# A change to a kernel

A Trainium2 kernel in raw Bass. Each change is traced through the code before it is run; then its result is given, and at the end why.

## The inputs

From the reference program:

~~~python
kernel_name = 'mk_conv_seq_d1_conv_nchw256_r4_8e952e'
~~~

The reference program's inputs, by name, type and shape:

~~~text
x: float32 [32, 64, 16, 16]
L0_conv_dw0_w: float32 [64, 1, 3, 3]
L0_conv_dw0_s: float32 [64]
L0_conv_dw0_b: float32 [64]
L0_conv_f0_w1: float32 [128, 64, 1, 1]
L0_conv_f0_s1: float32 [128]
L0_conv_f0_b1: float32 [128]
L0_conv_f0_w2: float32 [64, 128, 1, 1]
L0_conv_f0_s2: float32 [64]
L0_conv_f0_b2: float32 [64]
L0_conv_wq: float32 [64, 64]
L0_conv_wkv: float32 [128, 64]
L0_conv_pos: float32 [1, 49, 64]
L0_conv_scale_p: float32 [1, 1, 64]
L0_conv_dwc_w: float32 [16, 1, 5, 5]
L0_conv_dwc_b: float32 [16]
L0_conv_proj_w: float32 [64, 64]
L0_conv_proj_b: float32 [64]
L0_conv_dw1_w: float32 [64, 1, 3, 3]
L0_conv_dw1_s: float32 [64]
L0_conv_dw1_b: float32 [64]
L0_conv_f1_w1: float32 [128, 64, 1, 1]
L0_conv_f1_s1: float32 [128]
L0_conv_f1_b1: float32 [128]
L0_conv_f1_w2: float32 [64, 128, 1, 1]
L0_conv_f1_s2: float32 [64]
L0_conv_f1_b2: float32 [64]
~~~

## The kernel

This version passes the check below. Parts that the changes do not touch are left out, as marked.

~~~python
from contextlib import ExitStack
import numpy as np
import concourse.bass as bass
from concourse import mybir
F32 = mybir.dt.float32
ALU = mybir.AluOpType
ACT = mybir.ActivationFunctionType
AX_X = mybir.AxisListType.X
B, C, HW, HID = 32, 64, 16, 128
NH, HD, WR = 4, 16, 7
PX = HW * HW
NG = 8
GP = 2
GC = GP * PX
TOK = WR * HW
NT = 5
NS = 2 * NT
TC = 2 * C
GAP = PX + HW
RING = 3
# ... lines 21 to 24 left out
FIRST = [("eye3", 32), ("dw0w", 6), ("dw0s", 2), ("dw0b", 1), ("dw1w", 6), ("dw1s", 2), ("dw1b", 1),
         ("f0b1", 1), ("f0b2", 1), ("f1b1", 1), ("f1b2", 1), ("dwcb", 1), ("projb", 1), ("scale", C), ("pos", C)]
WEIGHTS = [("w1_0", 128), ("f0s1", 128), ("w2_0", C), ("f0s2", C), ("wqk", 128), ("wv", C),
           ("postok", 2 * C), ("proj", 128), ("w1_1", 128), ("f1s1", 128), ("w2_1", C), ("f1s2", C)]
def columns(table):
    at, out = 0, {}
    for name, n in table:
        out[name] = (at, at + n)
        at += n
    return out, at
CCOL, CTOT = columns(CONSTS)
FCOL, FTOT = columns(FIRST)
WCOL, WTOT = columns(WEIGHTS)
def shape_constants():
    c = np.zeros((128, CTOT), np.float32)
# ... lines 40 to 44 left out
    band_ok = tok < TOK
# ... lines 46 to 59 left out
    for row, padding in ((TOK, right), (0, below), (1, right | below)):
        put("pad_sum")[0:WR * WR, row] = padding
    put("mask_band")[TOK] = band_ok & (wx == 2)
# ... lines 63 to 65 left out
def window_matrix(w):
    t = np.zeros((TOK, HD, TOK), w.dtype)
# ... lines 68 to 75 left out
class Count:
    def __init__(self, sem):
        self.sem, self.n = sem, 0
    def mark(self, ins):
        ins.then_inc(self.sem, 1)
        self.n += 1
        return self.n
def window_block_kernel(nc, x, first, weights, consts, matrix, x3_out, out):
    x_v = x.rearrange("(g i) (e c) h w -> g c (i e) (h w)", i=2 * GP, e=2)
    out_v = out.rearrange("(g j a) c h w -> g (a c) j (h w)", j=GP, a=2)
    with ExitStack() as ctx:
        def sb(name, *shape, dt=F32):
            return ctx.enter_context(nc.sbuf_tensor(name, list(shape), dt))
        def sem(name):
            return ctx.enter_context(nc.semaphore(name))
# ... lines 91 to 97 stand in the diff
        def cc(name, p=128):
            a, b = CCOL[name]
            return cst[0:p, a:b]
        def ww(name, p=128):
            a, b = WCOL[name]
            return wts[0:p, a:b]
        def ff(name, p=128):
            a, b = FCOL[name]
            return fst[0:p, a:b]
        ident = cc("ident")
        xr = sb("xr", 96, RING, 2 * TILES, GAP)
        x3 = sb("x3", 128, 2, GP, GAP)
        x1 = sb("x1", 128, 2, GC)
        hid = sb("hid", 128, 2, 2, GC)
        x2 = sb("x2", 128, NG, GC)
        dwr = sb("dwr", 96, 2, 2, 3)
# ... lines 114 to 120 stand in the diff
        etile = sb("etile", 128, C)
        pose = sb("pose", 128, NS, C)
        kpad = sb("kpad", 49, 6, C)
        kpn = sb("kpn", 49, 4)
        tqk = sb("tqk", 128, 2, NS, TC)
        kraw = sb("kraw", 128, NS, C)
        sq = sb("sq", 128, NS, TC)
        t3 = sb("t3", 128, 2, NS, TC)
        s6 = sb("s6", 128, NS, TC)
        nrm = sb("nrm", 128, 4, 20)
        foc = sb("foc", 128, 2, 20)
        kf = sb("kf", 128, NS, C)
        vband = sb("vband", 128, NG, 8, C)
        vbot = sb("vbot", 128, NG, 2, C)
# ... lines 135 to 138 left out
        q2 = sb("q2", 128, NS, C)
        qt = sb("qt", 128, GP, PX)
        y = sb("y", 128, NG, GC)
        tband = sb("tband", TOK, HD, TOK)
        tbot = sb("tbot", 128, HD, 32)
        fmband = sb("fmband", TOK, NG * 8, C)
        fmbot = sb("fmbot", 128, NG * 2, C)
        f_in, w1_in, w2_in, c_in, t_in = sem("f_in"), sem("w1_in"), sem("w2_in"), sem("c_in"), sem("t_in")
        xr_in = [sem(f"xr_in{k}") for k in range(RING)]
# ... lines 148 to 154 stand in the diff
        kv_ps, kv_ready, ks_ps, prod_ready, q2_ready = sem("kv_ps"), sem("kv_ready"), sem("ks_ps"), sem("prod_ready"), sem("q2_ready")
        qt_ps, qt_ready, y_ps, y_ready = sem("qt_ps"), sem("qt_ready"), sem("y_ps"), sem("y_ready")
        fm_ps, fm_ready = sem("fm_ps"), sem("fm_ready")
        tp_ps, ysum_ready, pj_ps = sem("tp_ps"), sem("ysum_ready"), sem("pj_ps")
        stored = sem("stored")
        exp_ready, ln_ready, pad_root, warmed = sem("exp_ready"), sem("ln_ready"), sem("pad_root"), sem("warmed")
        pads_ps, projc_read = sem("pads_ps"), sem("projc_read")
        abs_ready, u_ready, taps_ready, ffn_ready = sem("abs_ready"), sem("u_ready"), sem("taps_ready"), sem("ffn_ready")
        qk_ready, pad_ratio, pads_focused = sem("qk_ready"), sem("pad_ratio"), sem("pads_focused")
        x3_stored = sem("x3_stored")
        dve_step, pads_taken = sem("dve_step"), sem("pads_taken")
        FM_SLOTS = {4: [0, 1, 2, 3, 4], 8: [5, 6, 7, 8, 9]}
        FM_BANK = [1, 2, 1, 2, 1, 1, 2, 1, 2, 1]
        FM_PARTS = [2, 0, 1, 3, 4, 0, 2, 3, 1, 4]
# ... lines 169 to 181 stand in the diff
            return bank(2 if g < NG - 1 else 4)
        def loads(m):
            return 48 * len(range(m % RING, m + 1, RING))
        block = ctx.enter_context(nc.Block())
        def taps_of(m, tile, dx):
            v = xr[:, m % RING, :, 0:PX]
            v = v.rearrange("p (j t) n -> p t j n", j=GP) if m < NG else v.rearrange("p (t j) n -> p t j n", j=GP)
# ... lines 189 to 191 left out
        def _(eng):
            eng.dma_start(fst[:, :], first).then_inc(f_in, 16)
            def load(m):
                if m >= RING:
                    eng.wait_ge(dw_ps, m - RING + 1)
                at = xr[:, m % RING, :, :]
                eng.dma_start(at[32:64, :, 0:PX], x_v[m]).then_inc(xr_in[m % RING], 16)
                eng.dma_start(at[0:32, :, HW:PX], x_v[m][:, :, 0:PX - HW]).then_inc(xr_in[m % RING], 16)
                eng.dma_start(at[64:96, :, 0:PX - HW], x_v[m][:, :, HW:PX]).then_inc(xr_in[m % RING], 16)
            def bounce(g):
                eng.wait_ge(x3_ready, g + 1)
                eng.dma_start(x3_out[g], x3[:, g % 2, :, :].rearrange("p j n -> p (j n)")).then_inc(x3_stored, 16)
            def spread(g):
                m = NG + g
                eng.wait_ge(x3_stored, 16 * (g + 1))
                eng.wait_ge(dw_ps, m - RING + 1)
                at = xr[:, m % RING, :, :].rearrange("p (t j) n -> p t (j n)", j=GP)
                n = GP * GAP
                src = x3_out[g].rearrange("(t c) n -> c t n", c=32)
                eng.dma_start(at[32:64], src).then_inc(xr_in[m % RING], 16)
                eng.dma_start(at[0:32, :, HW:n], src[:, :, 0:n - HW]).then_inc(xr_in[m % RING], 16)
                eng.dma_start(at[64:96, :, 0:n - HW], src[:, :, HW:n]).then_inc(xr_in[m % RING], 16)
            def store(g):
                eng.wait_ge(res_ready, NG + g + 1)
                eng.dma_start(out_v[g], y[:, g, :].rearrange("p (j n) -> p j n", j=GP)).then_inc(stored, 16)
            half = WCOL["f0s2"][1]
            load(0)
            eng.dma_start(wts[:, 0:half], weights[:, 0:half]).then_inc(w1_in, 16)
            load(1)
            eng.dma_start(wts[:, half:WTOT], weights[:, half:WTOT]).then_inc(w2_in, 16)
            for m in range(2, NG):
                load(m)
            for g in range(NG):
# ... lines 225 to 228 left out
            for g in range(3, NG):
                store(g)
            eng.wait_ge(stored, 16 * NG)
        @block.gpsimd
        def _(eng):
            eng.memset(x3[:, :, :, PX:GAP], 0.0).then_inc(zeroed, 1)
            eng.memset(wqk[:, :, :], 0.0).then_inc(zeroed, 1)
            eng.wait_ge(c_in, 16)
            def mask_band(g):
                eng.wait_ge(v_ready, 2 * (g + 1))
                if g >= 1:
                    eng.wait_ge(kv_ps, g)
                for w in range(3):
                    last = eng.tensor_scalar(vmb[:, w, :, :], vband[:, g, :, :], cc("win_band")[:, w:w + 1], 0.0,
                                             ALU.mult, ALU.add)
                last.then_inc(vm_ready, 1)
            def mask_bot(g):
                eng.wait_ge(v_ready, 2 * (g + 1))
                if g >= 1:
                    eng.wait_ge(kv_ps, g)
                for w in range(6):
                    last = eng.tensor_scalar(vmt[:, w, :, :], vbot[:, g, :, :], cc("win_bot")[:, w:w + 1], 0.0,
                                             ALU.mult, ALU.add)
                last.then_inc(vm_ready, 1)
            for g in range(NG):
# ... lines 254 to 256 left out
        def _(eng):
            def widened(m):
                s = m // NG
                eng.wait_ge(dw_ps, m + 1)
                if m >= 2:
                    eng.wait_ge(res_ready, m - 1)
                eng.activation(x1[:, m % 2, :], dw_bank(m), ACT.Identity, bias=ff(f"dw{s}b")).then_inc(x1_ready, 1)
            def hidden(m):
                s = m // NG
                for a in range(2):
                    eng.wait_ge(h_ps, 2 * m + a + 1)
                    if m >= 2 and a == 0:
                        eng.wait_ge(f_ps, m - 1)
# ... lines 270 to 280 stand in the diff
                if g >= 1:
                    eng.wait_ge(ratio_ready, g)
                eng.activation(sq[:, :, :], tqk[:, g % 2, :, :], ACT.Square).then_inc(sq_ready, 1)
            def sixth(g):
                eng.wait_ge(t3_ready, g + 1)
                if g >= 1:
                    eng.wait_ge(ratio_ready, g)
                eng.activation(s6[:, :, :], t3[:, g % 2, :, :], ACT.Square).then_inc(s6_ready, 1)
            def ratio(g):
                eng.wait_ge(ratio_ready, g + 1)
# ... lines 291 to 309 stand in the diff
                if part < 4:
                    src = bank(FM_BANK[c])[0:TOK].rearrange("p (d s h) -> p s d h", d=4, h=NH)
                    dst = fmband[:, 32 * half:32 * half + 32, 16 * part:16 * part + 16]
                else:
                    src = bank(FM_BANK[c]).rearrange("p (d s h) -> p s d h", d=HD, h=NH)
                    dst = fmbot[:, 8 * half:8 * half + 8, :]
                eng.activation(dst.rearrange("p s (d h) -> p s d h", h=NH), src, ACT.Copy).then_inc(fm_ready, 1)
# ... lines 317 to 323 left out
            widened(0)
            hidden(0)
            eng.wait_ge(pad_ratio, 1)
# ... lines 327 to 337 stand in the diff
            eng.dma_start(tband[:, :, :], matrix).then_inc(t_in, 16)
            eng.dma_start(tbot[32:64, :, :], matrix[0:32, :, 0:32]).then_inc(t_in, 16)
            eng.dma_start(tbot[96:128, :, :], matrix[0:32, :, 0:32]).then_inc(t_in, 16)
# ... lines 341 to 357 stand in the diff
            hidden(LAST + AHEAD)
            take_y(NG - 1)
            for m in range(LAST + AHEAD + 1, 2 * NG):
                widened(m)
                hidden(m)
        @block.tensor
        def _(eng):
            def conv(m):
                s = m // NG
# ... lines 367 to 382 stand in the diff
                    for tile in range(TILES):
                        dst = dw_bank(m)[32 * tile:32 * tile + 32].rearrange("p (r w) -> p r w", w=HW)
                        last = eng.matmul(dst[:, :, max(-dx, 0):HW - max(dx, 0)], dwst[:, s, tile % 2, dx + 1, :],
                                          taps_of(m, tile, dx), start=(dx == 0), stop=(dx == 1))
                last.then_inc(dw_ps, 1)
            def ffn1(m):
                s = m // NG
                eng.wait_ge(x1_ready, m + 1)
# ... lines 391 to 398 stand in the diff
                    eng.wait_ge(x3_ready, 7)
                for a in range(2):
                    p = slice(64 * a, 64 * a + 64)
                    eng.matmul(bank(P_H + a), w1t[p, s, :], x1[p, m % 2, :], start=True, stop=True).then_inc(h_ps, 1)
            def ffn2(m):
# ... lines 404 to 491 stand in the diff
                    last = eng.transpose(v[:, j, TOK * b:TOK * b + TOK], q2[0:TOK, 2 * t:2 * t + 2, :].rearrange("p s c -> p (s c)"), cc("ident", TOK)[:, 0:TOK])
                last.then_inc(qt_ps, 1)
# ... lines 494 to 499 stand in the diff
                            slot = (6 * j + 3 * wy + wx if wy < 2 else 12 + 3 * j + wx)
                            ry, rx = slice(WR * wy, min(WR * wy + WR, HW)), slice(WR * wx, min(WR * wx + WR, HW))
# ... lines 502 to 508 stand in the diff
            def window_conv(c):
                half, part = chunk(c)
                if c == 0:
                    eng.wait_ge(t_in, 48)
                same = [k for k in range(c) if FM_BANK[k] == FM_BANK[c]]
# ... lines 514 to 519 stand in the diff
                    for d in range(4):
                        dc = 4 * part + d
                        last = eng.matmul(out_ps[0:TOK, 128 * d:128 * d + 128], tband[:, dc, :],
                                          vband[0:TOK, gs, :, NH * dc:NH * dc + NH].rearrange("p g s h -> p (g s) h"),
                                          start=True, stop=True)
                else:
                    for dc in range(HD):
                        for p in (slice(32, 64), slice(96, 128)):
                            last = eng.matmul(out_ps[p, 32 * dc:32 * dc + 32], tbot[p, dc, :],
                                              vbot[p, gs, :, NH * dc:NH * dc + NH].rearrange("p g s h -> p (g s) h"),
                                              start=True, stop=True)
                last.then_inc(fm_ps, 1)
            def turn_fm(g):
                if g < 4:
                    eng.wait_ge(fm_ready, chunks_before(g + FM_FIRST))
                    eng.wait_ge(h_ready, 2 * (g + FM_FIRST + AHEAD))
                elif g == NG - 1:
                    eng.wait_ge(kv_ready, NG)
                else:
                    eng.wait_ge(fm_ready, 10)
                    eng.wait_ge(h_ready, 22)
                if g >= 1:
                    eng.wait_ge(ysum_ready, g)
                v = turn_bank(g).rearrange("p (j n) -> p j n", j=GP)
                eng.transpose(v[:, :, PX - 64:PX], fmbot[:, 2 * g:2 * g + 2, :].rearrange("p s c -> p (s c)"), ident)
                for t in range(4):
                    b, j = divmod(t, 2)
                    s = 8 * g + 2 * t
# ... lines 548 to 554 stand in the diff
                eng.matmul(project_bank(g), ww("proj"), y[:, g, :],
                           start=True, stop=True).then_inc(pj_ps, 1)
# ... lines 557 to 563 stand in the diff
            eng.wait_ge(ffn_ready, 1)
            ffn1(0)
            conv(1)
# ... lines 567 to 618 stand in the diff
                ffn1(m + 1)
            ffn2(2 * NG - 1)
        @block.vector
        def _(eng):
# ... lines 623 to 625 left out
            def spread_taps(s):
                link(eng.tensor_tensor(dwr[:, s, :, :], ff(f"dw{s}w", 96).rearrange("p (e x) -> p e x", e=2),
                                       ff(f"dw{s}s", 96).unsqueeze(2).broadcast_to([96, 2, 3]), ALU.mult))
                link(eng.tensor_scalar(dwr[32:64, s, :, 1], dwr[32:64, s, :, 1], 1.0, None, ALU.add))
                return eng.tensor_tensor(dwst[:, s, :, :, :].rearrange("p e x c -> p (e x) c"),
                                         ff("eye3", 96).unsqueeze(1).broadcast_to([96, 6, 32]),
                                         dwr[:, s, :, :].rearrange("p e x -> p (e x)").unsqueeze(2).broadcast_to([96, 6, 32]),
                                         ALU.mult)
            def residual(m):
                s, g = divmod(m, NG)
# ... lines 636 to 657 stand in the diff
                    eng.wait_ge(t3_ready, g - 1)
                    eng.wait_ge(sq_ready, g - 1)
                eng.scalar_tensor_tensor(tqk[:, g % 2, :, C:TC], kraw[:, :, :], 0.0,
                                         etile[:, :].unsqueeze(1).broadcast_to([128, NS, C]), ALU.max, ALU.add)\
                   .then_inc(tk_ready, 1)
            def cubes(g):
                eng.wait_ge(sq_ready, g + 1)
                eng.wait_ge(tk_ready, g + 1)
                eng.tensor_tensor(t3[:, g % 2, :, :], sq[:, :, :], tqk[:, g % 2, :, :], ALU.mult).then_inc(t3_ready, 1)
            def norm2(g):
                eng.wait_ge(sq_ready, g + 1)
                step.mark(eng.tensor_reduce(nrm[:, 0, :], sq[:, :, :].rearrange("p s (k c) -> p (s k) c", c=C), AX_X, ALU.add))
            def norm6(g):
                eng.wait_ge(s6_ready, g + 1)
                link(eng.tensor_reduce(nrm[:, 1, :], s6[:, :, :].rearrange("p s (k c) -> p (s k) c", c=C), AX_X, ALU.add))
                link(eng.reciprocal(nrm[:, 2, :], nrm[:, 1, :]))
                eng.tensor_tensor(nrm[:, 3, :], nrm[:, 0, :], nrm[:, 2, :], ALU.mult).then_inc(ratio_ready, 1)
            def ratio_of(g, qk, n):
                f = foc[:, g % 2, :].rearrange("p (s k) -> p s k", k=2)[:, :, qk]
                return f.unsqueeze(2).broadcast_to([128, NS, n])
            def k_focus(g):
# ... lines 679 to 681 left out
                f = ratio_of(g, 1, C)
                for p, slots in ((slice(0, TOK), slice(0, 8)), (slice(32, 64), slice(8, 10)), (slice(64, 128), slice(8, 10))):
                    last = eng.tensor_tensor(kf[p, slots, :], t3[p, g % 2, slots, C:TC], f[p, slots], ALU.mult)
# ... lines 685 to 691 stand in the diff
                eng.wait_ge(prod_ready, g + 1)
                step.mark(eng.tensor_reduce(den[:, 0, :], q2[:, :, :].rearrange("p s (h c) -> p (s h) c", c=HD), AX_X, ALU.add))
                step.sum = step.n
            def q_scale(g):
                eng.wait_ge(dve_step, step.sum)
                fq = ratio_of(g, 0, NH)
                def by_head(k):
                    return den[:, k, :].rearrange("p (s h) -> p s h", s=NS)
                link(eng.tensor_tensor(by_head(1), by_head(0), fq, ALU.mult))
                link(eng.tensor_scalar(den[:, 2, :], den[:, 1, :], EPS, None, ALU.add))
                link(eng.reciprocal(den[:, 3, :], den[:, 2, :]))
                step.mark(eng.tensor_tensor(by_head(4), by_head(3), fq, ALU.mult))
                step.den = step.n
            def q_final(g):
                eng.wait_ge(dve_step, step.den)
                if g >= 1:
                    eng.wait_ge(qt_ps, g)
                r = den[:, 4, :].unsqueeze(2).broadcast_to([128, NS * NH, HD])
                for a in range(2):
                    eng.tensor_tensor(q2[:, a:8:2, :].rearrange("p s (h c) -> p s h c", c=HD),
                                      t3[:, g % 2, 4 * a:4 * a + 4, 0:C].rearrange("p s (h c) -> p s h c", c=HD),
                                      r[:, 16 * a:16 * a + 16, :].rearrange("p (s h) c -> p s h c", h=NH), ALU.mult)
                eng.tensor_tensor(q2[:, 8:10, :].rearrange("p s (h c) -> p s h c", c=HD),
                                  t3[:, g % 2, 8:10, 0:C].rearrange("p s (h c) -> p s h c", c=HD),
                                  r[:, 32:40, :].rearrange("p (s h) c -> p s h c", h=NH), ALU.mult).then_inc(q2_ready, 1)
            def add_fm(g):
                eng.wait_ge(tp_ps, g + 1)
                eng.wait_ge(y_ready, g + 1)
                eng.tensor_tensor(y[:, g, :], y[:, g, :], turn_bank(g), ALU.add).then_inc(ysum_ready, 1)
            def attended(g):
                m = NG + g
# ... lines 723 to 725 left out
                elif g >= 2:
                    eng.wait_ge(x3_stored, 16 * (g - 1))
                eng.scalar_tensor_tensor(x3[:, g % 2, :, 0:PX], project_bank(g).rearrange("p (j n) -> p j n", j=GP),
                                         projc[:, 0:1], x2[:, g, :].rearrange("p (j n) -> p j n", j=GP),
                                         ALU.add, ALU.add).then_inc(x3_ready, 1)
            eng.memset(xr[0:32, :, :, 0:HW], 0.0).then_inc(xr_zero, 1)
            eng.memset(xr[64:96, :, :, PX - HW:PX], 0.0).then_inc(xr_zero, 1)
            def scale_ffn(s):
                eng.tensor_tensor(w1t[:, s, :], ww(f"w1_{s}"), ww(f"f{s}s1"), ALU.mult)
                eng.tensor_tensor(w2t[:, s, :], ww(f"w2_{s}"), ww(f"f{s}s2"), ALU.mult).then_inc(ffn_ready, 1)
            eng.wait_ge(f_in, 16)
            spread_taps(0).then_inc(taps_ready, 1)
            link(eng.tensor_scalar(sp[:, 4, :], ff("scale"), -1.0, None, ALU.mult))
            eng.tensor_tensor(sp[:, 0, :], ff("scale"), sp[:, 4, :], ALU.max).then_inc(abs_ready, 1)
            eng.wait_ge(exp_ready, 1)
            eng.tensor_scalar(sp[:, 2, :], sp[:, 1, :], 1.0, None, ALU.add).then_inc(u_ready, 1)
# ... lines 742 to 744 left out
            link(eng.tensor_tensor(sp[:, 5, :], sp[:, 5, :], sp[:, 6, :], ALU.add))
# ... lines 746 to 750 left out
            link(eng.tensor_tensor(sp[:, 6, :], sp[:, 3, :], sp[:, 6, :], ALU.add))
            link(eng.tensor_tensor(sp[:, 6, :], sp[:, 6, :], sp[:, 5, :], ALU.mult))
            link(eng.scalar_tensor_tensor(sp[:, 7, :], ff("scale"), 0.0, sp[:, 6, :], ALU.max, ALU.add))
            link(eng.reciprocal(inv[:, :], sp[:, 7, :]))
            link(eng.tensor_scalar(etile[:, :], inv[:, :], EPS, None, ALU.mult))
            link(eng.tensor_tensor(kpad[:, 0, :], ff("pos", 49), inv[0:49, :], ALU.mult))
            link(eng.tensor_scalar(kpad[:, 1, :], ff("pos", 49), 0.0, EPS, ALU.max, ALU.add))
            link(eng.tensor_tensor(kpad[:, 2, :], kpad[:, 1, :], inv[0:49, :], ALU.mult))
            link(eng.tensor_tensor(kpad[:, 3, :], kpad[:, 2, :], kpad[:, 2, :], ALU.mult))
            link(eng.tensor_reduce(kpn[:, 0:1], kpad[:, 3, :], AX_X, ALU.add))
            link(eng.tensor_tensor(kpad[:, 4, :], kpad[:, 2, :], kpad[:, 3, :], ALU.mult))
            link(eng.tensor_tensor(kpad[:, 3, :], kpad[:, 4, :], kpad[:, 4, :], ALU.mult))
            link(eng.tensor_reduce(kpn[:, 1:2], kpad[:, 3, :], AX_X, ALU.add))
            link(eng.reciprocal(kpn[:, 1:2], kpn[:, 1:2]))
            eng.tensor_tensor(kpn[:, 3:4], kpn[:, 0:1], kpn[:, 1:2], ALU.mult).then_inc(pad_ratio, 1)
            eng.wait_ge(warmed, 1)
# ... lines 767 to 773 stand in the diff
            for kind, slots in ((0, slice(0, 8)), (1, slice(8, 10))):
                n = slots.stop - slots.start
                link(eng.tensor_tensor(pose[:, slots, :], ww("postok")[:, C * kind:C * kind + C].unsqueeze(1).broadcast_to([128, n, C]),
                                       inv[:, :].unsqueeze(1).broadcast_to([128, n, C]), ALU.mult))
            eng.wait_ge(pad_root, 1)
# ... lines 779 to 800 stand in the diff
                    k_raw(g1)
                    q_t(g1)
# ... lines 803 to 822 stand in the diff
            q_scale(7)
            attended(4)
            q_final(7)
# ... lines 826 to 829 left out
            residual(11)
            add_fm(7)
            attended(7)
            for m in range(12, 2 * NG):
                residual(m)
def kernel(**inputs):
# ... lines 836 to 841 left out
    w, first = np.zeros((128, WTOT), dt), np.zeros((128, FTOT), dt)
# ... lines 843 to 849 left out
    for s in range(2):
# ... lines 851 to 854 left out
        put(f"f{s}b2", f[f"f{s}_b2"], 2)
# ... lines 856 to 860 left out
    put("dwcb", np.concatenate([f["dwc_b"][order[i] % HD:order[i] % HD + 1] for i in range(C)]), 2)
    put("projb", f["proj_b"], 2)
# ... lines 863 to 865 left out
    put("wqk", np.concatenate([f["wq"], f["wkv"][:C]]).T, 2)
    put("wv", f["wkv"][C:][order].T, 2)
    proj = np.zeros((2, C, 2, C), dt)
    for a in range(2):
        proj[a, :, a] = f["proj_w"][:, order].T
    put("proj", proj.reshape(128, 128))
# ... lines 872 to 875 left out
    x3_out = nc.dram_tensor("x3_out", (NG, 128, GP * GAP), F32, kind="Internal").ap()
# ... lines 877 to 879 left out
~~~

## The check

Each version is built for the chip and then run in the instruction-level simulator with its race detector on. The run must end, and the outputs must be finite and agree with the reference within bounds. A version can fail by a data race, a semaphore race, a deadlock, NaN or inf, wrong values, a read of memory that it has not written, or a refusal by the build. The simulator fills memory that was never written with NaN and refuses most reads of bytes that still belong to an earlier tile.

## Change 1, to the kernel above

~~~diff
--- before.py
+++ after.py
@@ -91,7 +91,7 @@
         ps = ctx.enter_context(nc.psum_tensor("ps", [128, 8 * 512], F32))
         def bank(k, n=1):
             return ps[:, 512 * k:512 * (k + n)]
-        P_DW, P_H, P_QK, P_V = 0, 1, 3, 6
+        P_DW, P_H, P_QKV, P_KS = 0, 1, 3, 6
         cst = sb("cst", 128, CTOT)
         wts = sb("wts", 128, WTOT)
         fst = sb("fst", 128, FTOT)
@@ -114,7 +114,7 @@
         dwst = sb("dwst", 96, 2, 2, 3, 32)
         w1t = sb("w1t", 128, 2, 128)
         w2t = sb("w2t", 128, 2, C)
-        wqk = sb("wqk_bd", 128, 4, C)
+        wqk = sb("wqkv_bd", 128, 6, C)
         projc = sb("projc", 128, 1)
         sp = sb("sp", 128, 8, C)
         inv = sb("inv", 128, C)
@@ -148,7 +148,7 @@
         zeroed, xr_zero = sem("zeroed"), sem("xr_zero")
         x3_ready, dw_ps, x1_ready = sem("x3_ready"), sem("dw_ps"), sem("x1_ready")
         h_ps, h_ready, f_ps, res_ready = sem("h_ps"), sem("h_ready"), sem("f_ps"), sem("res_ready")
-        qk_ps, v_ps, tq_ready, kraw_ready, tk_ready = sem("qk_ps"), sem("v_ps"), sem("tq_ready"), sem("kraw_ready"), sem("tk_ready")
+        qkv_ps, tq_ready, kraw_ready, tk_ready = sem("qkv_ps"), sem("tq_ready"), sem("kraw_ready"), sem("tk_ready")
         sq_ready, t3_ready, s6_ready = sem("sq_ready"), sem("t3_ready"), sem("s6_ready")
         ratio_ready, foc_ready, kf_ready = sem("ratio_ready"), sem("foc_ready"), sem("kf_ready")
         v_ready, vm_ready = sem("v_ready"), sem("vm_ready")
@@ -169,13 +169,17 @@
         LAST = NG + 1
         AHEAD = 2
         FM_FIRST = 5
-        DW_BANK = [0, 7] + [0] * 10 + [5, 6, 7, 0]
+        DW_BANK = [0, 3] + [0] * 10 + [5, 6, 7, 0]
         def chunk(c):
             return c // 5, FM_PARTS[c]
         def chunks_before(n):
             return sum(len(chunks) for slot, chunks in FM_SLOTS.items() if slot < n)
         def dw_bank(m):
             return bank(DW_BANK[m])
+        def ffn_bank(m):
+            return bank(DW_BANK[m] if m > 1 else 0)
+        def qkv():
+            return ps[:, 512 * P_QKV:512 * (P_QKV + 5)].rearrange("p (s n) -> p s n", s=NS)
         def turn_bank(g):
             return bank(1 if g < NG - 1 else 3)
         def project_bank(g):
@@ -270,11 +274,12 @@
                     eng.activation(hid[:, m % 2, a, :], bank(P_H + a), ACT.Relu,
                                    bias=ff(f"f{s}b1")).then_inc(h_ready, 1)
             def take_v(g):
-                eng.wait_ge(v_ps, g + 1)
-                src = ps[:, 512 * P_V:512 * P_V + 1024].rearrange("p (a n) -> p a n", a=2)
+                eng.wait_ge(kraw_ready, g + 1)
+                eng.wait_ge(tq_ready, g + 1)
+                src = qkv()[:, :, 2 * C:3 * C]
                 eng.activation(vband[:, g, :, :].rearrange("p (t a) c -> p a t c", a=2),
-                               src[:, :, 0:4 * C].rearrange("p a (t c) -> p a t c", c=C), ACT.Copy).then_inc(v_ready, 1)
-                eng.activation(vbot[:, g, :, :], src[:, :, 4 * C:5 * C], ACT.Copy).then_inc(v_ready, 1)
+                               src[:, 0:8, :].rearrange("p (a t) c -> p a t c", a=2), ACT.Copy).then_inc(v_ready, 1)
+                eng.activation(vbot[:, g, :, :], src[:, 8:10, :], ACT.Copy).then_inc(v_ready, 1)
             def squares(g):
                 eng.wait_ge(tq_ready, g + 1)
                 eng.wait_ge(tk_ready, g + 1)
@@ -291,19 +296,19 @@
                 eng.activation(foc[:, g % 2, :], nrm[:, 3, :], ACT.Sqrt).then_inc(foc_ready, 1)
             def take_qt(g):
                 eng.wait_ge(qt_ps, g + 1)
-                eng.activation(qt[:, :, :], bank(P_V).rearrange("p (j n) -> p j n", j=GP), ACT.Copy).then_inc(qt_ready, 1)
+                eng.activation(qt[:, :, :], bank(P_KS).rearrange("p (j n) -> p j n", j=GP), ACT.Copy).then_inc(qt_ready, 1)
             def take_kv(g):
                 eng.wait_ge(kv_ps, g + 1)
                 if g >= 1:
                     eng.wait_ge(y_ps, g)
-                src = ps[:, 512 * P_QK:512 * P_QK + 1536].rearrange("p (k n) -> p k n", k=3)[:, :, 0:384]
+                src = ps[:, 512 * P_QKV:512 * P_QKV + 1536].rearrange("p (k n) -> p k n", k=3)[:, :, 0:384]
                 for h in range(NH):
                     last = eng.activation(kv[:, :, :].rearrange("p (k s) c -> p k (s c)", k=3)[:, :, h:384:NH],
                                           src[:, :, h:384:NH], ACT.Copy, scale=cc("head_mask")[:, h:h + 1])
                 last.then_inc(kv_ready, 1)
             def take_y(g):
                 eng.wait_ge(y_ps, g + 1)
-                eng.activation(y[:, g, :], bank(P_V + 1), ACT.Copy).then_inc(y_ready, 1)
+                eng.activation(y[:, g, :], bank(0), ACT.Copy).then_inc(y_ready, 1)
             def take_fm(c):
                 eng.wait_ge(fm_ps, c + 1)
                 half, part = chunk(c)
@@ -327,11 +332,12 @@
             eng.activation(kpn[:, 2:3], kpn[:, 3:4], ACT.Sqrt).then_inc(pad_root, 1)
             widened(1)
             hidden(1)
+            take_v(0)
             squares(0)
             widened(2)
             sixth(0)
             hidden(2)
-            take_v(0)
+            take_v(1)
             ratio(0)
             widened(3)
             hidden(3)
@@ -341,17 +347,23 @@
             eng.wait_ge(c_in, 16)
             for n in range(2, LAST):
                 g1, g2 = n - 1, n - 2
+                if n > 2:
+                    take_v(g1)
                 squares(g1)
+                sixth(g1)
                 take_kv(g2)
                 widened(n + AHEAD)
-                sixth(g1)
-                take_v(g1)
-                hidden(n + AHEAD)
                 take_qt(g2)
-                ratio(g1)
-                for k in FM_SLOTS.get(n, []):
-                    take_fm(k)
-                take_y(g2)
+                if n in FM_SLOTS:
+                    for k in FM_SLOTS[n]:
+                        take_fm(k)
+                    ratio(g1)
+                    take_y(g2)
+                    hidden(n + AHEAD)
+                else:
+                    hidden(n + AHEAD)
+                    ratio(g1)
+                    take_y(g2)
             widened(LAST + AHEAD)
             take_kv(NG - 1)
             take_qt(NG - 1)
@@ -367,16 +379,14 @@
                 eng.wait_ge(xr_in[m % RING], loads(m))
                 if m == 0:
                     eng.wait_ge(xr_zero, 2)
-                elif m == 2:
-                    eng.wait_ge(res_ready, 1)
-                elif 2 < m < 12:
+                elif 2 <= m < 12:
                     eng.wait_ge(res_ready, m)
                 elif m == 12:
                     eng.wait_ge(kv_ready, NG)
                 elif m == 13:
                     eng.wait_ge(qt_ready, NG)
                 elif m == 14:
-                    eng.wait_ge(y_ready, NG)
+                    eng.wait_ge(prod_ready, NG)
                 elif m == 15:
                     eng.wait_ge(res_ready, 12)
                 for dx in (0, -1, 1):
@@ -391,8 +401,10 @@
                 if m >= 1:
                     eng.wait_ge(h_ready, 2 * m)
                 n = m - AHEAD
-                if n > min(FM_SLOTS):
-                    eng.wait_ge(fm_ready, chunks_before(n))
+                if m == 2:
+                    eng.wait_ge(pads_taken, 1)
+                if n >= min(FM_SLOTS):
+                    eng.wait_ge(fm_ready, chunks_before(n + 1))
                 if FM_FIRST <= n < LAST:
                     eng.wait_ge(x3_ready, n - FM_FIRST + 1)
                 elif n == LAST:
@@ -404,88 +416,69 @@
                 s = m // NG
                 for a in range(2):
                     eng.wait_ge(h_ready, 2 * m + a + 1)
-                    last = eng.matmul(dw_bank(m)[64 * a:64 * a + 64], w2t[:, s, :], hid[:, m % 2, a, :], start=True, stop=True)
+                    if m == 1 and a == 0:
+                        eng.wait_ge(res_ready, 1)
+                    if 4 <= m < 12 and a == 0:
+                        eng.wait_ge(y_ready, m - 3)
+                    last = eng.matmul(ffn_bank(m)[64 * a:64 * a + 64], w2t[:, s, :], hid[:, m % 2, a, :], start=True, stop=True)
                 last.then_inc(f_ps, 1)
-            def project_qk(g):
+            def project_qkv(g):
                 if g == 0:
                     eng.wait_ge(qk_ready, 1)
+                    eng.wait_ge(x1_ready, 2)
                 eng.wait_ge(res_ready, g + 1)
                 if g == 1:
                     eng.wait_ge(kraw_ready, 1)
                     eng.wait_ge(tq_ready, 1)
+                    eng.wait_ge(v_ready, 2)
                 if g >= 2:
                     eng.wait_ge(kv_ready, g - 1)
+                    eng.wait_ge(prod_ready, g - 1)
+                    eng.wait_ge(qt_ready, g - 1)
                 for t in range(4):
                     at = PX * (t % 2) + TOK * (t // 2)
                     for a in range(2):
                         p = slice(64 * a, 64 * a + 64)
-                        o = 512 * (P_QK + a) + TC * t
-                        eng.matmul(ps[:, o:o + TC], x2[p, g, at:at + 128], wqk[p, 2 * a:2 * a + 2, :],
-                                   start=True, stop=True)
+                        eng.matmul(qkv()[:, 4 * a + t, 0:3 * C], x2[p, g, at:at + 128],
+                                   wqk[p, 3 * a:3 * a + 3, :].rearrange("p s c -> p (s c)"), start=True, stop=True)
                 for j in range(GP):
-                    at, o = PX * j + PX - 64, 512 * (P_QK + 2)
-                    last = eng.matmul(ps[64 * j:64 * j + 64, o:o + 2 * TC], x2[:, g, at:at + 64],
+                    at = PX * j + PX - 64
+                    last = eng.matmul(qkv()[64 * j:64 * j + 64, 8:10, 0:3 * C], x2[:, g, at:at + 64],
                                       wqk[:, :, :].rearrange("p s c -> p (s c)"), start=True, stop=True)
-                last.then_inc(qk_ps, 1)
+                last.then_inc(qkv_ps, 1)
             def pad_sums():
                 eng.wait_ge(c_in, 16)
-                eng.wait_ge(v_ready, 2)
                 eng.wait_ge(pads_focused, 1)
-                eng.matmul(bank(7)[:, 447:448], ww("proj"), ff("dwcb"), start=True, stop=True)
-                eng.matmul(bank(7)[:, 448:512], cc("pad_sum", 49), kpad[:, 5, :], start=True, stop=True).then_inc(pads_ps, 1)
-            def project_v(g):
-                if g == 0:
-                    eng.wait_ge(res_ready, 2)
-                if g >= 1:
-                    eng.wait_ge(prod_ready, g)
-                for t in range(4):
-                    at = PX * (t % 2) + TOK * (t // 2)
-                    for a in range(2):
-                        p = slice(64 * a, 64 * a + 64)
-                        o = 512 * (P_V + a) + C * t
-                        eng.matmul(ps[:, o:o + C], x2[p, g, at:at + 128], ww("wv")[p], start=True, stop=True)
-                for j in range(GP):
-                    at = PX * j + PX - 64
-                    for a in range(2):
-                        p = slice(64 * a, 64 * a + 64)
-                        o = 512 * (P_V + a) + 4 * C
-                        last = eng.matmul(ps[64 * j:64 * j + 64, o:o + C], x2[p, g, at:at + 64], ww("wv")[p],
-                                          start=True, stop=True)
-                last.then_inc(v_ps, 1)
+                eng.wait_ge(h_ready, 3)
+                eng.matmul(bank(P_H)[:, 447:448], ww("proj"), ff("dwcb"), start=True, stop=True)
+                eng.matmul(bank(P_H)[:, 448:512], cc("pad_sum", 49), kpad[:, 5, :], start=True, stop=True).then_inc(pads_ps, 1)
             def key_value(g):
                 eng.wait_ge(kf_ready, g + 1)
                 eng.wait_ge(vm_ready, 2 * (g + 1))
                 if g + 1 < NG:
-                    eng.wait_ge(kraw_ready, g + 2)
-                    eng.wait_ge(tq_ready, g + 2)
+                    eng.wait_ge(v_ready, 2 * (g + 2))
                 for t in range(4):
                     b, j = divmod(t, 2)
                     for a in range(2):
-                        o = 512 * (P_QK + j) + 192 * b
+                        o = 512 * (P_QKV + j) + 192 * b
                         eng.matmul(ps[64 * a:64 * a + 64, o:o + 192], kf[:, 4 * a + t, :],
                                    vmb[:, :, 2 * t + a, :], start=True, stop=True)
                 for a in range(2):
-                    o = 512 * (P_QK + 2)
+                    o = 512 * (P_QKV + 2)
                     last = eng.matmul(ps[64 * a:64 * a + 64, o:o + 384], kf[:, 8 + a, :],
                                       vmt[:, :, a, :], start=True, stop=True)
                 last.then_inc(kv_ps, 1)
             def key_sum(g):
                 eng.wait_ge(kf_ready, g + 1)
-                eng.wait_ge(v_ready, 2 * (g + 1))
-                if g == 0:
-                    eng.wait_ge(projc_read, 1)
-                    eng.wait_ge(pads_taken, 1)
-                if g >= 1:
-                    eng.wait_ge(qt_ready, g)
-                    eng.wait_ge(y_ready, g)
-                o = 512 * P_V
+                eng.wait_ge(v_ready, 2 * min(g + 2, NG))
+                o = 512 * P_KS
                 eng.matmul(ps[:, o:o + 512], cc("mask_band"), kf[:, 0:8, :].rearrange("p s c -> p (s c)"), start=True, stop=True)
                 eng.matmul(ps[:, o + 512:o + 640], cc("mask_bot"), kf[:, 8:10, :].rearrange("p s c -> p (s c)"),
                            start=True, stop=True).then_inc(ks_ps, 1)
             def turn_q(g):
                 eng.wait_ge(q2_ready, g + 1)
                 eng.wait_ge(v_ready, 2 * min(g + 2, NG))
-                v = bank(P_V).rearrange("p (j n) -> p j n", j=GP)
+                v = bank(P_KS).rearrange("p (j n) -> p j n", j=GP)
                 eng.transpose(v[:, :, PX - 64:PX], q2[:, 8:10, :].rearrange("p s c -> p (s c)"), ident)
                 for t in range(4):
                     b, j = divmod(t, 2)
@@ -494,6 +487,7 @@
             def attend(g):
                 eng.wait_ge(kv_ready, g + 1)
                 eng.wait_ge(qt_ready, g + 1)
+                eng.wait_ge(x1_ready, g + 2 * AHEAD + 1)
                 for j in range(GP):
                     for wy in range(3):
                         for wx in range(3):
@@ -502,7 +496,7 @@
                             for a in range(2):
                                 p = slice(64 * a, 64 * a + 64)
                                 src = qt[p, j, :].rearrange("p (h w) -> p h w", w=HW)[:, ry, rx]
-                                dst = ps[p, 512 * (P_V + 1) + PX * j:512 * (P_V + 1) + PX * j + PX]
+                                dst = ps[p, PX * j:PX * j + PX]
                                 dst = dst.rearrange("p (h w) -> p h w", w=HW)[:, ry, rx]
                                 last = eng.matmul(dst, kv[p, slot, :], src, start=True, stop=True)
                 last.then_inc(y_ps, 1)
@@ -514,6 +508,7 @@
                 if same:
                     eng.wait_ge(fm_ready, same[-1] + 1)
                 eng.wait_ge(v_ready, 8 * (half + 1))
+                eng.wait_ge(h_ready, 2 * (4 * half + 4 + AHEAD))
                 gs = slice(4 * half, 4 * half + 4)
                 out_ps = bank(FM_BANK[c])
                 if part < 4:
@@ -548,7 +543,7 @@
                     last = eng.transpose(v[:, j, TOK * b:TOK * b + TOK],
                                          fmband[:, s:s + 2, :].rearrange("p s c -> p (s c)"), cc("ident", TOK)[:, 0:TOK])
                 last.then_inc(tp_ps, 1)
-            def project(g):
+            def project_out(g):
                 eng.wait_ge(ysum_ready, g + 1)
                 if g >= 1:
                     eng.wait_ge(x3_ready, g)
@@ -557,7 +552,7 @@
             eng.wait_ge(zeroed, 2)
             zeros = wqk[:, :, :].rearrange("p s c -> p (s c)")
             for k in range(7):
-                last = eng.matmul(bank(P_H + 1)[:, 0:256], zeros[:, 0:128], zeros, start=True, stop=True)
+                last = eng.matmul(bank(P_H + 1)[:, 0:256], zeros[:, 0:128], zeros[:, 0:256], start=True, stop=True)
             last.then_inc(warmed, 1)
             eng.wait_ge(taps_ready, 1)
             conv(0)
@@ -567,52 +562,56 @@
             ffn2(0)
             ffn1(1)
             eng.wait_ge(w2_in, 16)
-            project_qk(0)
+            project_qkv(0)
+            pad_sums()
             ffn2(1)
             conv(2)
-            project_qk(1)
             ffn1(2)
-            project_v(0)
+            project_qkv(1)
             ffn2(2)
-            pad_sums()
             conv(3)
             ffn1(3)
-            ffn2(3)
             for n in range(2, LAST):
                 g1, g2, c = n - 1, n - 2, n - FM_FIRST
                 if n > 2:
-                    project_qk(g1)
+                    project_qkv(g1)
+                    ffn2(n + AHEAD - 1)
                 if 0 <= c:
                     turn_fm(c)
                 key_sum(g2)
                 key_value(g2)
+                if n == 2:
+                    ffn2(3)
                 conv(n + AHEAD)
                 if 0 <= c:
-                    project(c)
-                project_v(g1)
-                ffn1(n + AHEAD)
+                    project_out(c)
                 turn_q(g2)
-                ffn2(n + AHEAD)
-                for k in FM_SLOTS.get(n, []):
-                    window_conv(k)
-                attend(g2)
+                if n in FM_SLOTS:
+                    for k in FM_SLOTS[n]:
+                        window_conv(k)
+                    attend(g2)
+                    ffn1(n + AHEAD)
+                else:
+                    ffn1(n + AHEAD)
+                    attend(g2)
+            ffn2(10)
             turn_fm(4)
             key_sum(7)
-            project(4)
+            project_out(4)
             conv(11)
             turn_fm(5)
             key_value(7)
-            project(5)
+            project_out(5)
             turn_fm(6)
             turn_q(7)
-            project(6)
+            project_out(6)
             ffn1(11)
             attend(7)
             conv(12)
             ffn2(11)
             turn_fm(7)
             ffn1(12)
-            project(7)
+            project_out(7)
             for m in range(12, 2 * NG - 1):
                 conv(m + 1)
                 ffn2(m)
@@ -636,22 +635,20 @@
                 eng.wait_ge(f_ps, m + 1)
                 eng.wait_ge(x1_ready, m + 1)
                 dst = x2[:, g, :] if s == 0 else y[:, g, :]
-                eng.scalar_tensor_tensor(dst, dw_bank(m), ff(f"f{s}b2"), x1[:, m % 2, :], ALU.add, ALU.add)\
+                eng.scalar_tensor_tensor(dst, ffn_bank(m), ff(f"f{s}b2"), x1[:, m % 2, :], ALU.add, ALU.add)\
                    .then_inc(res_ready, 1)
-            def qk_src():
-                return ps[:, 512 * P_QK:512 * P_QK + NS * TC].rearrange("p (s n) -> p s n", s=NS)
             def q_t(g):
-                eng.wait_ge(qk_ps, g + 1)
+                eng.wait_ge(qkv_ps, g + 1)
                 if g >= 2:
                     eng.wait_ge(t3_ready, g - 1)
-                eng.scalar_tensor_tensor(tqk[:, g % 2, :, 0:C], qk_src()[:, :, 0:C], 0.0,
+                eng.scalar_tensor_tensor(tqk[:, g % 2, :, 0:C], qkv()[:, :, 0:C], 0.0,
                                          etile[:, :].unsqueeze(1).broadcast_to([128, NS, C]), ALU.max, ALU.add)\
                    .then_inc(tq_ready, 1)
             def k_raw(g):
-                eng.wait_ge(qk_ps, g + 1)
+                eng.wait_ge(qkv_ps, g + 1)
                 if g >= 1:
                     eng.wait_ge(tk_ready, g)
-                eng.tensor_tensor(kraw[:, :, :], qk_src()[:, :, C:TC], pose[:, :, :], ALU.add).then_inc(kraw_ready, 1)
+                eng.tensor_tensor(kraw[:, :, :], qkv()[:, :, C:TC], pose[:, :, :], ALU.add).then_inc(kraw_ready, 1)
             def k_t(g):
                 eng.wait_ge(kraw_ready, g + 1)
                 if g >= 2:
@@ -685,7 +682,7 @@
                 last.then_inc(kf_ready, 1)
             def q_dot(g):
                 eng.wait_ge(ks_ps, g + 1)
-                o = 512 * P_V
+                o = 512 * P_KS
                 eng.tensor_tensor(q2[:, :, :], ps[:, o:o + NS * C].rearrange("p (s c) -> p s c", s=NS),
                                   t3[:, g % 2, :, 0:C], ALU.mult).then_inc(prod_ready, 1)
             def q_sum(g):
@@ -767,7 +764,8 @@
             eng.wait_ge(w2_in, 16)
             for a in range(2):
                 p = slice(64 * a, 64 * a + 64)
-                last = eng.tensor_tensor(wqk[p, 2 * a:2 * a + 2, :], ww("wqk")[p].rearrange("p (s c) -> p s c", s=2),
+                eng.tensor_copy(wqk[p, 3 * a + 2, :], ww("wv")[p])
+                last = eng.tensor_tensor(wqk[p, 3 * a:3 * a + 2, :], ww("wqk")[p].rearrange("p (s c) -> p s c", s=2),
                                          inv[p].unsqueeze(1).broadcast_to([64, 2, C]), ALU.mult)
             last.then_inc(qk_ready, 1)
             residual(0)
@@ -779,22 +777,21 @@
             eng.tensor_scalar(kpad[:, 5, :], kpad[:, 4, :], kpn[:, 2:3], None, ALU.mult).then_inc(pads_focused, 1)
             k_raw(0)
             q_t(0)
+            residual(1)
             k_t(0)
-            residual(1)
+            eng.wait_ge(pads_ps, 1)
+            eng.tensor_tensor(projc[:, :], bank(P_H)[:, 447:448], ff("projb"), ALU.add).then_inc(projc_read, 1)
+            eng.tensor_copy(kf[96:128, 0:8, :], bank(P_H)[96:128, 448:512].unsqueeze(1).broadcast_to([32, 8, C]))
+            eng.tensor_copy(kf[0:32, 8:10, :], bank(P_H)[0:32, 448:512].unsqueeze(1).broadcast_to([32, 2, C])).then_inc(pads_taken, 1)
             cubes(0)
             norm2(0)
+            residual(2)
             k_raw(1)
             q_t(1)
             k_t(1)
-            residual(2)
             norm6(0)
-            eng.wait_ge(pads_ps, 1)
-            eng.tensor_tensor(projc[:, :], bank(7)[:, 447:448], ff("projb"), ALU.add).then_inc(projc_read, 1)
-            eng.tensor_copy(kf[96:128, 0:8, :], bank(7)[96:128, 448:512].unsqueeze(1).broadcast_to([32, 8, C]))
-            eng.tensor_copy(kf[0:32, 8:10, :], bank(7)[0:32, 448:512].unsqueeze(1).broadcast_to([32, 2, C])).then_inc(pads_taken, 1)
             eng.wait_ge(pads_taken, 1)
             k_focus(0)
-            residual(3)
             for n in range(2, LAST):
                 g1, g2, c = n - 1, n - 2, n - FM_FIRST
                 if n > 2:
@@ -803,20 +800,24 @@
                     k_t(g1)
                 if 0 <= c:
                     add_fm(c)
+                if n > 2:
+                    residual(n + AHEAD - 1)
                 if n == 3:
                     spread_taps(1).then_inc(taps_ready, 1)
                     scale_ffn(1)
+                cubes(g1)
                 q_dot(g2)
                 q_sum(g2)
-                cubes(g1)
+                if n == 2:
+                    residual(3)
+                q_scale(g2)
+                q_final(g2)
                 if 0 <= c:
                     attended(c)
-                q_scale(g2)
-                q_final(g2)
                 norm2(g1)
                 norm6(g1)
                 k_focus(g1)
-                residual(n + AHEAD)
+            residual(10)
             add_fm(4)
             q_dot(7)
             q_sum(7)
~~~

### Trace

1. Hunks in order.
- P_QKV=3, P_KS=6: five banks 3–7 hold q, k and v in ten slots of 256 floats.
- `wqk` grows to 6 x C, one KiB wider (0.5 KiB growth).
- `qk_ps` and `v_ps` merge into `qkv_ps`.
- DW_BANK[1] becomes 3. `ffn_bank` puts m=1 into bank 0.
- `take_v` waits on kraw and tq. `take_qt` reads bank 6, `take_y` bank 0.
- The ACT order changes; in slots n=4 and 8, take_fm goes ahead of hidden.
- conv waits change: m=2 falls into the general case, m=14 uses prod_ready.
- ffn1 gains pads_taken and an earlier fm_ready. ffn2 gains res_ready and y_ready.
- pad_sums moves to bank 1. project_v goes, with its prod_ready and res_ready waits.
- key_value and key_sum wait on v_ready; key_sum loses projc_read, pads_taken, qt_ready and y_ready.
- attend writes bank 0 and waits on x1_ready. window_conv gains an h_ready wait.
- The PE order changes: window_conv now precedes ffn1(n+2). On DVE, attended(c) moves after q_final, and the pads move earlier.

2. The size of `wqk` corrected: 6*64*4 = 1536 bytes against 1024, so growth is 512 bytes. No space sum is needed.

3. Does the new projection cross a bank? Slot 4a+t starts at float 256*(4a+t) and holds 192. a=0 uses banks 3 and 4, a=1 uses 5 and 6. The two row tiles (partitions 0–63 and 64–127 of x2) therefore never share a bank. The tail writes slots 8 and 9, both in bank 7, 384 columns over the full K. Rows 0–63 of `wqk` fill slots 0–2 and rows 64–127 fill slots 3–5; the rest is zero from gpsimd's memset. The new tensor_copy follows `eng.wait_ge(warmed, 1)`, itself behind `zeroed`. Contents are right.

4. Early bank 0 and 3. conv(1) fills bank 3; widened(1) reads it; project_qkv(0) has `eng.wait_ge(x1_ready, 2)`. ffn2(1) writes bank 0 after res_ready 1, so residual(0) has read it. conv(2) waits res_ready 2. All ordered.

5. Pads in bank 1. ffn1(1) filled it; h_ready 3 means hidden(1), a=0, has read it. ffn1(2) waits pads_taken 1, which follows the projc read and both copies on DVE. Is there a cycle? pad_sums needs pads_focused, which DVE issues after residual(0) and pad_root; ACT gives pad_root after hidden(0). DVE then runs k_raw(0), q_t(0), and residual(1) needs ffn2(1), after pad_sums. No cycle.

6. qkv(1): waits kraw 1, tq 1 and v_ready 2, so all readers of banks 3–7 have finished. take_v waits for kraw and tq of the same g, so ACT and DVE never read those banks together. For g=2, `kv_ready` 1, `prod_ready` 1 and `qt_ready` 1 cover banks 3–5, 6–7 and 6.

7. Removed waits of key_sum. For g=0, v_ready 4 covers qkv(1). For g=7, bank 6 held qt(6); attend(6) on the same PE queue already waited qt_ready 7. y no longer lives in bank 7. key_value(7) overwrites kv(6), and attend(6) waited kv_ready 7.

8. Bank 0 in steady state, n=5: conv(7) writes after res_ready 7. widened(7) reads, x1_ready 8. attend(3) waits x1_ready 3+4+1=8. take_y(3) gives y_ready 4. ffn2(7) waits y_ready 4, and residual(7) precedes conv(8). At the end ffn2(10) waits y_ready 7, attend(7) waits x1_ready 12, ffn2(11) waits y_ready 8, conv(15) waits res_ready 12. conv(12), (13) and (14) use banks 5, 6 and 7 after kv_ready, qt_ready and prod_ready 8. Each reader is covered.

9. Cycle check, n=2: DVE does cubes(1), q_dot(0), residual(3); PE does key_sum(0), key_value(0), ffn2(3), conv(4). ffn2(3) needs h_ready 8 from the ACT prologue. n=4: window_conv(0..4) needs h_ready 12, hidden(5) of iteration 3; take_fm on ACT precedes hidden(6), matching ffn1(6) after window_conv. No cycle found.

10. Banks 1 and 2 around window_conv. At n=4, c=-1, so only the hidden layer used them, and h_ready 12 covers hidden(5). At n=8, c=3, and they also carry turn_fm(3) in bank 1 and project_out(3) in bank 2 (`return bank(2 if g < NG - 1 else 4)`).
PE order at n=8: project_qkv(7), ffn2(9), turn_fm(3), key_sum(6), key_value(6), conv(10), project_out(3), turn_q(6), window_conv(5..9), attend(6), ffn1(10).
Bank 1: project_out(3) waits ysum_ready 4, so add_fm(3) has read bank 1 before window_conv(5). Closed.
Bank 2: attended(3) on DVE reads `project_bank(3)` and raises x3_ready to 4. Who makes window_conv(6), with FM_BANK[6]=2, wait for that read?

11. The waits between project_out(3) and window_conv(6):
- turn_q(6): q2_ready 7 and v_ready 16.
- window_conv(5): fm_ready 5, v_ready 16, h_ready 2*(4+4+2)=20.
- window_conv(6): the latest earlier chunk in bank 2 is 3, so fm_ready 4; v_ready 16; h_ready 20.
q2_ready 7 comes from q_final(6). DVE order is now q_scale(6), q_final(6), then attended(3), so it proves nothing about attended(3). h_ready 20 is hidden(9) of ACT iteration 7; v_ready 16 is take_v(7). Neither depends on attended(3). The remaining x3_ready wait in project_out(3) is for 3, the previous group.
The wait that names x3_ready 4 is in ffn1(10), n=8: `eng.wait_ge(x3_ready, n - FM_FIRST + 1)`. Formerly ffn1(n+AHEAD) stood before window_conv; now it stands after it.

12. Is this only an unlikely timing? project_out(3) finishes, and attended(3) may start only behind q_final(6); turn_q(6) is released by that same q_final(6). PE then does five transposes and the four matmuls of window_conv(5) before touching bank 2, while DVE reads 512 columns of it. By the Trainium skill's PSUM page, a TensorE write and a VectorE read of one bank and quadrant at once is a collision. No semaphore separates them. window_conv(6), part 2, writes partitions below TOK, overlapping the read.

13. Weighing: projection layout, bank 0 rotation and pads close; no cycle appears. One fault remains, unordered on every schedule: PE overwrites bank 2 at n=8 with chunk 6 while attended(3) may still be reading project_out(3). The forecast is a data race on PSUM bank 2.

Verdict before the run: it fails with a data race (chance of passing: 6 in 100).

### Result

The version failed with a data race.

~~~text
PsumBankConflict: PSUM bank conflict (core 0): DVE READ(ps) and the earlier PE WRITE(ps) both use PSUM bank 2, partitions 0-31, and nothing orders them: the earlier instruction is PE instruction #676 and engine DVE is only synchronized with PE instructions through #663.
Prior Instruction I-1499 :  PE Matmult out=[dt.float32@ps_set+1408:[[4096, 112], [1, 128]]] in=[dt.float32@vband_set+2092:[[4096, 112], [64, 32], [1, 4]], dt.float32@tband_set+1232:[[1792, 112], [1, 112]]] start_tensor_calc=True stop_tensor_calc=True tile_size=(128, 128) tile_position=(0, 0)  update:S[fm_ps]++1
Current Instruction I-2261 : DVE TensorScalarPtr wait:S[x3_stored]>=32 out=[dt.float32@x3_set+544:[[1088, 128], [272, 2], [1, 256]]] in=[dt.float32@ps_set+1024:[[4096, 128], [1, 512]], dt.float32@projc_set:[[1, 128], [1, 1]], dt.float32@x2_set+1536:[[4096, 128], [1, 512]]] op0=AluOpType.add reverse0=False op1=AluOpType.add reverse1=False apply_transpose=False is_tensor_scalar_addr=False is_scalar_tensor_tensor=True is_tensor_tensor_scan=False negate_second_output=False  update:S[x3_ready]++1
~~~

## Trying a fix

Steps 10 to 13 found this fault. `ps_set+1408` with `tband_set+1232` (dc 11) is the last matmul of window_conv(6); `x2_set+1536` is attended(3), reading bank 2 from `ps_set+1024`. PE #676 follows the last synchronized #663. The second half must wait for x3_ready 4.

~~~diff
--- before.py
+++ after.py
@@ -510,4 +510,6 @@
                 eng.wait_ge(v_ready, 8 * (half + 1))
                 eng.wait_ge(h_ready, 2 * (4 * half + 4 + AHEAD))
+                if half == 1:
+                    eng.wait_ge(x3_ready, max(FM_SLOTS) - FM_FIRST + 1)
                 gs = slice(4 * half, 4 * half + 4)
                 out_ps = bank(FM_BANK[c])
~~~

The count is 8 - 5 + 1 = 4, so bank 2 is free before chunk 6. attended(3) needs q_final(6), project_out(3) and the store of x3 group 1; the PE parts of these precede window_conv(5), so no cycle appears. At n=4 no wait is added, since nothing was projected. The tail's bank 0 and banks 3 to 7 counts recount clean; a hidden fault there is the remaining risk. Chance of passing: 88 in 100.

The patched version passed the check.

The pass confirms that chunk 6 now follows `attended(3)` and that the cycle check held, although lines 225 to 228, which likely carry the store of x3, are left out; the patched version was not run on a chip. The wait cures the fault. It also holds chunk 5, in bank 1, which `ysum_ready` 4 already covered, so that chunk's overlap with `attended(3)` is given up. A wait at chunk 6 alone would keep it.

## Why change 1 failed

Two orders protected bank 2 in the passing kernel. `ffn1(10)`, with its wait for `x3_ready` 4, stood before `window_conv`. On DVE, `attended(c)` stood before `q_scale(g2)` and `q_final(g2)`, so `q2_ready` 7 also implied the read. The change moved both.

A chip could be harmed too: the Trainium skill's PSUM page says that a TensorE write and a VectorE read on one bank and quadrant at once raise an error, and colliding reads mostly return wrong data. If the write lands first, the projection is overwritten.

The trace in hindsight. Steps 10 to 12 decided it, and their waits hold when recounted. Step 1's "one KiB wider" is false: the growth is 512 bytes, as step 2 corrected. Step 10's "only the hidden layer used them" is too narrow: the warm-up matmuls and `pad_sums` also used these banks, but earlier, and the pads are closed by `pads_taken` in step 5. The trace named the `ffn1` move outright and used the other lost protection, the later `attended(3)`, in step 11. The cycle check of step 9 could not cover the left-out lines, such as the body of the gpsimd loop.

To carry over. When a block that carries a semaphore wait moves behind another PSUM writer, or a reader moves behind the signal that used to imply it, list for each later writer of that bank which remaining wait proves the last read finished.
